# A change to a kernel

A Trainium2 kernel in raw Bass. Each change is traced through the code before it is run; then its result is given, and at the end why.

## The inputs

The reference program's inputs, by name, type and shape:

~~~text
L0_attn_a_x: float32 [2, 1024, 128]
L0_attn_a_w_attn: float32 [128, 384]
L0_attn_a_w_proj: float32 [128, 128]
L0_attn_a_lambda_q1: float32 [4]
L0_attn_a_lambda_q2: float32 [4]
L0_attn_a_lambda_k1: float32 [4]
L0_attn_a_lambda_k2: float32 [4]
L0_attn_a_gamma: float32 [8]
L0_attn_b_Wq: float32 [128, 1024]
L0_attn_b_bq: float32 [1024]
L0_attn_b_Wk: float32 [128, 1024]
L0_attn_b_bk: float32 [1024]
L0_attn_b_Wv: float32 [128, 1024]
L0_attn_b_bv: float32 [1024]
L0_attn_b_Wo: float32 [1024, 128]
L0_attn_b_bo: float32 [128]
L0_ffn_W: float32 [128, 128]
L0_ffn_Wp: float32 [32, 128]
L0_ffn_bp: float32 [32]
L0_ffn_sim: float32 [32, 4]
L0_ffn_temp: float32 [1]
L0_ffn_Wd0: float32 [1, 128]
L0_ffn_Wu0: float32 [128, 1]
L0_ffn_Wd1: float32 [2, 128]
L0_ffn_Wu1: float32 [128, 2]
L0_ffn_Wd2: float32 [4, 128]
L0_ffn_Wu2: float32 [128, 4]
L0_ffn_Wd3: float32 [8, 128]
L0_ffn_Wu3: float32 [128, 8]
~~~

## The kernel

This version passes the check below. Parts that the changes do not touch are left out, as marked.

~~~python
from contextlib import ExitStack
import concourse.bass as bass
from concourse import mybir
F32 = mybir.dt.float32
BF16 = mybir.dt.bfloat16
ALU = mybir.AluOpType
ACT = mybir.ActivationFunctionType
X = mybir.AxisListType.X
P = 128
D = 128
BATCH = 2
T = 1024
NT = T // P
TILES = BATCH * NT
EPS = 1e-5
NEG = -1e30
BIG = 3e38
LAMBDA_INIT = 0.2
A_HD = 4
A_V = 8
GROUPS = 8
TERM_Q = (0, 0, 1, 0, 1, 2)
TERM_K = (0, 1, 0, 2, 1, 0)
M_ROW = len(TERM_Q) * A_HD
H = 16
C = 64
HID = H * C
QKV = 4 * HID
PROJ = 32
E = 4
R_PAD = 8
CLAMP_MAX = 4.605170185988092
FT = 4
class Count:
    def __init__(self, sem, per, first=0):
        self.sem, self.per, self.first, self.n = sem, per, first, 0
    def at(self, it, k):
        return it * self.per + (self.first + k)
# ... lines 39 to 41 left out
    def check(self):
        assert self.n == self.per, (self.sem, self.n, self.per)
def phase_a1(nc, a, loads, x_all, k, t32, rows_q, rows_k, rq, rk, v1, sq):
    S = TILES // FT
    with ExitStack() as ctx:
        sb = lambda n, s, d=F32: ctx.enter_context(nc.sbuf_tensor("a1_" + n, s, d))
        sem = lambda n, per=0: Count(ctx.enter_context(nc.semaphore("a1_" + n)), per)
# ... lines 49 to 52 left out
        ps_t = ctx.enter_context(nc.psum_tensor("a1_ps_t", [P, 2, FT * P], F32))
        ps_qk = ctx.enter_context(nc.psum_tensor("a1_ps_qk", [P, 2, 2, FT * P], F32))
        ps_v = ctx.enter_context(nc.psum_tensor("a1_ps_v", [P, FT * P], F32))
        ps_n = ctx.enter_context(nc.psum_tensor("a1_ps_n", [PROJ, E], F32))
        x_loaded = sem("x_loaded")
        first_loaded = sem("first_loaded")
        loaded = sem("loaded")
        filled = sem("filled")
        stat_step = sem("stat_step", 5)
        rstd_ready = sem("rstd_ready", 1)
# ... lines 63 to 72 left out
        norm_psum = sem("norm_psum", 1)
        block = ctx.enter_context(nc.Block())
        piece = lambda s: slice(s * FT, (s + 1) * FT)
        cols = lambda s: slice(s * FT * P, (s + 1) * FT * P)
        first = ("ident", "w_attn")
        rest = [name for name in loads if name not in first]
        @block.sync
        def _(sp):
            sp.dma_start(x_all[:], a["x"]).then_inc(x_loaded.sem, 16)
            for name in rest[0::2]:
                sp.dma_start(k[name][:], a[name]).then_inc(loaded.sem, 16)
            sp.wait_ge(loaded.sem, 16 * len(rest))
        def parts(eng_ns, eng, step, rows, i, s):
            left = qk[:, i, cols(s)]
            for part in range(3):
                dst = rows[:, part, cols(s)]
                eng_ns.tensor_copy(dst, left).then_inc(step.sem, 1)
                eng.wait_ge(step.sem, step.next(0))
                if part < 2:
                    eng_ns.tensor_tensor(left, left, dst, ALU.subtract).then_inc(step.sem, 1)
                    eng.wait_ge(step.sem, step.next(0))
        @block.vector
        def _(dve):
            nc.vector.memset(k["ones3"][:], 1.0)
            nc.vector.memset(rq[:], 0.0)
            dve.wait_ge(x_loaded.sem, 16)
            layernorm_statistics(nc, dve, stat_step, x_all[:], xn, sq, st, 0)
            dve.wait_ge(rstd_ready.sem, 1)
            for s in range(S):
                nc.vector.tensor_tensor(xn[:, piece(s)], xn[:, piece(s)],
                                        st[:, 3, piece(s)].unsqueeze(2).broadcast_to([P, FT, D]), ALU.mult).then_inc(xn_ready.sem, 1)
            dve.wait_ge(loaded.sem, 16 * len(rest))
            lams = k["lams"]
            nc.vector.tensor_tensor(k["tmp"][:, 0:2, :], lams[:, 0:4:2, :], lams[:, 1:4:2, :], ALU.mult).then_inc(const_step.sem, 1)
            dve.wait_ge(const_step.sem, const_step.next(0))
            nc.vector.tensor_reduce(lams[:, 2, 0:2], k["tmp"][:, 0:2, :], X, ALU.add).then_inc(const_step.sem, 1)
            dve.wait_ge(const_step.sem, const_step.next(0))
            nc.vector.tensor_scalar(t32[:, 4, 0:1], k["temp"][:], CLAMP_MAX, None, ALU.min).then_inc(const_step.sem, 1)
            dve.wait_ge(const_step.sem, const_step.next(0))
            nc.vector.tensor_tensor(t32[:, 0, :], k["sim"][:], k["sim"][:], ALU.mult).then_inc(const_step.sem, 1)
            dve.wait_ge(const_step.sem, const_step.next(0))
            for s in range(S):
                dve.wait_ge(qkv_taken.sem, 3 * s + 1)
                parts(nc.vector, dve, q_step, rows_q, 0, s)
            dve.wait_ge(norm_psum.sem, 1)
            nc.vector.tensor_copy(t32[:, 1, :], ps_n[:]).then_inc(const_step.sem, 1)
            dve.wait_ge(const_step.sem, const_step.next(0))
            dve.wait_ge(norm_ready.sem, 1)
            nc.vector.tensor_scalar(t32[:, 3, :], t32[:, 2, :], 1e-12, None, ALU.max).then_inc(const_step.sem, 1)
            dve.wait_ge(const_step.sem, const_step.next(0))
            nc.vector.reciprocal(t32[:, 5, :], t32[:, 3, :]).then_inc(const_step.sem, 1)
            dve.wait_ge(const_step.sem, const_step.next(0))
            nc.vector.tensor_tensor(t32[:, 0, :], k["sim"][:], t32[:, 5, :], ALU.mult).then_inc(const_step.sem, 1)
            dve.wait_ge(const_step.sem, const_step.next(0))
            dve.wait_ge(exps_done.sem, 2)
            nc.vector.tensor_scalar(k["simn"][:], t32[:, 0, :], t32[:, 4, 1:2], None, ALU.mult).then_inc(const_step.sem, 1)
            dve.wait_ge(const_step.sem, const_step.next(0))
            nc.vector.tensor_tensor(k["tmp"][:, 3, 0:1], lams[:, 0, 0:1], lams[:, 0, 1:2], ALU.subtract).then_inc(const_step.sem, 1)
            dve.wait_ge(const_step.sem, const_step.next(0))
            nc.vector.tensor_scalar(k["lam"][:], k["tmp"][:, 3, 0:1], LAMBDA_INIT, None, ALU.add).then_inc(const_step.sem, 1)
            dve.wait_ge(const_step.sem, const_step.next(0))
            nc.vector.tensor_scalar(k["gamma8"][:], k["gamma"][:], 1.0 - LAMBDA_INIT, None, ALU.mult).then_inc(const_step.sem, 1)
            dve.wait_ge(const_step.sem, const_step.next(0))
            const_step.check()
        @block.gpsimd
        def _(pool):
            nc.gpsimd.memset(k["pw"][:], -0.5).then_inc(filled.sem, 1)
            nc.gpsimd.memset(k["ph"][:], 0.5).then_inc(filled.sem, 1)
            nc.gpsimd.memset(k["ones32"][:], 1.0).then_inc(filled.sem, 1)
            nc.gpsimd.memset(v1[:], 0.0).then_inc(filled.sem, 1)
            pool.wait_ge(filled.sem, 4)
            nc.gpsimd.memset(v1[:, :, :, A_V:A_V + 1], 1.0).then_inc(filled.sem, 1)
            nc.gpsimd.memset(rk[:], 1.0).then_inc(filled.sem, 1)
            pool.wait_ge(filled.sem, 3)
            pool.wait_ge(stat_step.sem, 5)
            nc.gpsimd.tensor_tensor(st[:, 3, :], st[:, 2, :], k["pw"][:, 0:TILES], ALU.pow).then_inc(rstd_ready.sem, 1)
            for s in range(S):
                pool.wait_ge(qkv_taken.sem, 3 * s + 2)
                parts(nc.gpsimd, pool, k_step, rows_k, 1, s)
            pool.wait_ge(const_step.sem, 5)
            nc.gpsimd.tensor_tensor(t32[:, 2, :], t32[:, 1, :], k["ph"][0:PROJ, 0:E], ALU.pow).then_inc(norm_ready.sem, 1)
        @block.scalar
        def _(act):
            for name in first:
                act.dma_start(k[name][:], a[name]).then_inc(first_loaded.sem, 16)
            for name in rest[1::2]:
                act.dma_start(k[name][:], a[name]).then_inc(loaded.sem, 16)
            def copy_xnT(s):
                act.wait_ge(xnT_psum.sem, s + 1)
                nc.scalar.copy(xnT[:, cols(s)], ps_t[:, s % 2]).then_inc(xnT_ready.sem, 1)
            copy_xnT(0)
            act.wait_ge(filled.sem, 5)
            for s in range(S):
                if s + 1 < S:
                    copy_xnT(s + 1)
                act.wait_ge(qkv_psum.sem, 3 * s + 1)
                nc.scalar.activation(qk[:, 0, cols(s)], ps_qk[:, s % 2, 0], ACT.Copy, scale=1.0 / A_HD).then_inc(qkv_taken.sem, 1)
                act.wait_ge(qkv_psum.sem, 3 * s + 2)
                nc.scalar.copy(qk[:, 1, cols(s)], ps_qk[:, s % 2, 1]).then_inc(qkv_taken.sem, 1)
                act.wait_ge(qkv_psum.sem, 3 * s + 3)
                nc.scalar.copy(v1[:, piece(s), :, 0:A_V], ps_v[:].rearrange("p (n v c) -> p n v c", n=FT, c=A_V)).then_inc(qkv_taken.sem, 1)
            act.wait_ge(const_step.sem, 3)
            nc.scalar.activation(k["lams"][:, 0, 0:2], k["lams"][:, 2, 0:2], ACT.Exp).then_inc(exps_done.sem, 1)
            nc.scalar.activation(t32[:, 4, 1:2], t32[:, 4, 0:1], ACT.Exp).then_inc(exps_done.sem, 1)
        @block.tensor
        def _(pe):
            def turn(s):
                pe.wait_ge(xn_ready.sem, s + 1)
                if s >= 2:
                    pe.wait_ge(xnT_ready.sem, s - 1)
                for n in range(FT):
                    last = nc.tensor.transpose(ps_t[:, s % 2, n * P:(n + 1) * P], xn[:, s * FT + n, :], k["ident"][:])
                last.then_inc(xnT_psum.sem, 1)
            pe.wait_ge(first_loaded.sem, 16 * len(first))
            turn(0)
            for s in range(S):
                if s + 1 < S:
                    turn(s + 1)
                pe.wait_ge(xnT_ready.sem, s + 1)
                for i in range(2):
                    if s >= 2:
                        pe.wait_ge(qkv_taken.sem, 3 * (s - 2) + i + 1)
                    nc.tensor.matmul(ps_qk[:, s % 2, i], k["w_attn"][:, i * D:(i + 1) * D], xnT[:, cols(s)],
                                     start=True, stop=True).then_inc(qkv_psum.sem, 1)
                if s >= 1:
                    pe.wait_ge(qkv_taken.sem, 3 * s)
                for n in range(FT):
                    last = nc.tensor.matmul(ps_v[:, n * P:(n + 1) * P], xnT[:, (s * FT + n) * P:(s * FT + n + 1) * P],
                                            k["w_attn"][:, 2 * D:3 * D], start=True, stop=True)
                last.then_inc(qkv_psum.sem, 1)
            pe.wait_ge(filled.sem, 3)
            pe.wait_ge(const_step.sem, 4)
            nc.tensor.matmul(ps_n[:], k["ones32"][:], t32[:, 0, :], start=True, stop=True).then_inc(norm_psum.sem, 1)
def layernorm_statistics(nc, dve, step, x, xn, sq, st, it):
    n = xn.shape[1]
# ... lines 208 to 216 left out
    dve.wait_ge(step.sem, step.next(it))
    nc.vector.tensor_scalar(st[:, 2, :], st[:, 1, :], 1.0 / D, EPS, ALU.mult, ALU.add).then_inc(step.sem, 1)
def phase_a2(nc, rows_q, rows_k, rq, rk, v1, att, k):
    JOBS = BATCH * GROUPS
    with ExitStack() as ctx:
        sb = lambda n, s, d=F32: ctx.enter_context(nc.sbuf_tensor("a2_" + n, s, d))
        sem = lambda n, per=1: Count(ctx.enter_context(nc.semaphore("a2_" + n)), per)
        negm = sb("negm", [P, 2, NT, 4])
        mrows = sb("mrows", [P, NT, P], BF16)
        ex = sb("ex", [P, 3, 4, 512])
        o_sb = sb("o_sb", [P, T])
        rd = sb("rd", [P, NT, 4])
        oh = sb("oh", [P, NT * 2, 2, A_V])
        bias_parts = sb("bias_parts", [P, 3, QKV // P], BF16)
        ps = ctx.enter_context(nc.psum_tensor("a2_ps", [P, 8, 512], F32))
        units = [(t, hh) for t in range(4) for hh in ((0, 1), (2, 3))] + [(t, (hh,)) for t in range(4, NT) for hh in range(4)]
        groups = [(0, sbk) for sbk in range(4)] + [(1, sbk) for sbk in range(NT)]
        U, G = len(units), len(groups)
        STEPS = 4 * G
        ST_SLOTS, ST_BANK, O_BANK, ITEM_BANK = 3, 0, 3, 4
        EARLY, EARLY_ROWS, TURN_ITEM = 5, 3, 6
        DIAGONAL = [at for at, (half, sbk) in enumerate(groups) if sbk * P >= 512 * half]
        masked = sem("masked", len(DIAGONAL))
        ready = sem("ready")
        scaled = sem("scaled", 2)
        bias_step = sem("bias_step", 5)
        bias_moved = ctx.enter_context(nc.semaphore("a2_bias_moved"))
        spread = [ctx.enter_context(nc.semaphore(f"a2_spread{g}")) for g in range(GROUPS)]
        SPREAD = 16 * 2 * 4 * len(TERM_Q)
        item_psum = sem("item_psum")
        item_taken = sem("item_taken")
        split_step = sem("split_step", 5)
        rows_added = sem("rows_added")
        st_psum = sem("st_psum", STEPS)
        exp_done = sem("exp_done", STEPS)
        values_done = sem("values_done", G)
        o_copied = sem("o_copied", 2)
        divided = sem("divided", 2)
        out_step = sem("out_step", 2)
        block = ctx.enter_context(nc.Block())
        def items(n):
            later = [("max", n + 1, u) for u in range(0 if n < 0 else EARLY, U) if n + 1 < JOBS]
            if n >= 1:
                later.insert(min(TURN_ITEM, len(later)), ("turn", n - 1, 0))
            early = [("max", n + 2, u) for u in range(EARLY) if n + 2 < JOBS]
            if n + 1 < JOBS:
                early.insert(min(EARLY_ROWS, len(early)), ("rows", n + 1, 0))
            return later + early
        ITEMS = [item for n in range(-1, JOBS) for item in items(n)] + [("turn", JOBS - 1, 0)]
        number = {item: i for i, item in enumerate(ITEMS)}
        def item_banks(i):
            return ps[:, ITEM_BANK + 2 * (i % 2):ITEM_BANK + 2 * (i % 2) + 2, :].rearrange("p a b -> p (a b)")
        def queries_of(half, sbk):
            lo = max(512 * half, sbk * P)
            return lo, 512 * half + 512
        @block.gpsimd
        def _(pool):
            def split(n):
                pool.wait_ge(item_taken.sem, number[("max", n, U - 1)] + 1)
                if n >= 1:
                    pool.wait_ge(item_psum.sem, number[("rows", n - 1, 0)] + 1)
                dst = mrows[:].rearrange("p n (h r) -> p n h r", h=4)
                for part in range(3):
                    rows = dst[:, :, :, M_ROW + part]
                    nc.gpsimd.tensor_copy(rows, negm[:, n % 2]).then_inc(split_step.sem, 1)
                    pool.wait_ge(split_step.sem, split_step.at(n, 2 * part + 1))
                    if part < 2:
                        nc.gpsimd.tensor_tensor(negm[:, n % 2], negm[:, n % 2], rows, ALU.subtract).then_inc(split_step.sem, 1)
                        pool.wait_ge(split_step.sem, split_step.at(n, 2 * part + 2))
            def mask(n, at):
                pool.wait_ge(exp_done.sem, exp_done.at(n, 4 * at + 4))
                block_diagonal = ex[:, (G * n + at) % 3, :, 0:P]
                nc.gpsimd.affine_select(block_diagonal, block_diagonal, [[0, 4], [1, P]], ALU.is_ge, 0.0, base=0,
                                        channel_multiplier=-1).then_inc(masked.sem, 1)
            def combine(n):
                g, b = n // BATCH, n % BATCH
                pool.wait_ge(divided.sem, divided.at(n, 2))
                nc.gpsimd.tensor_scalar(oh[:, :, 1, :], oh[:, :, 1, :], k["lam"][:], None, ALU.mult).then_inc(out_step.sem, 1)
                pool.wait_ge(out_step.sem, out_step.at(n, 1))
                dst = att[:, b * NT:(b + 1) * NT, g * 2 * A_V:(g + 1) * 2 * A_V].rearrange("p n (v c) -> p n v c", v=2)
                heads = oh[:].rearrange("p (n v) s c -> p n v s c", n=NT)
                nc.gpsimd.tensor_tensor(dst, heads[:, :, :, 0, :], heads[:, :, :, 1, :], ALU.subtract).then_inc(out_step.sem, 1)
            nc.gpsimd.memset(mrows[:], 0.0).then_inc(ready.sem, 1)
            nc.gpsimd.tensor_scalar(k["wqkv"][:, 0, :], k["wqkv"][:, 0, :], 0.125, None, ALU.mult).then_inc(scaled.sem, 1)
            nc.gpsimd.tensor_scalar(k["bias"][0:HID // 32, :], k["bias"][0:HID // 32, :], 0.125, None, ALU.mult).then_inc(scaled.sem, 1)
            pool.wait_ge(scaled.sem, 2)
            for part in range(3):
                nc.gpsimd.tensor_copy(bias_parts[:, part, :], k["bias"][:]).then_inc(bias_step.sem, 1)
                pool.wait_ge(bias_step.sem, bias_step.next(0))
                if part < 2:
                    nc.gpsimd.tensor_tensor(k["bias"][:], k["bias"][:], bias_parts[:, part, :],
                                            ALU.subtract).then_inc(bias_step.sem, 1)
                    pool.wait_ge(bias_step.sem, bias_step.next(0))
            pool.wait_ge(ready.sem, 1)
            split(0)
            for n in range(JOBS):
                for at in DIAGONAL:
                    mask(n, at)
                    if at == 2 and n >= 1:
                        combine(n - 1)
                    if at == 9 and n + 1 < JOBS:
                        split(n + 1)
            combine(JOBS - 1)
            pool.wait_ge(out_step.sem, out_step.at(JOBS - 1, 2))
        @block.sync
        def _(sp):
            def spread_rows(g):
                for h in range(4):
                    src = slice((4 * g + h) * A_HD, (4 * g + h + 1) * A_HD)
                    for t in range(len(TERM_Q)):
                        dst = slice(32 * h + t * A_HD, 32 * h + (t + 1) * A_HD)
                        sp.dma_start(rq[dst, g], rows_q[src, TERM_Q[t]]).then_inc(spread[g], 16)
                        sp.dma_start(rk[dst, g], rows_k[src, TERM_K[t]]).then_inc(spread[g], 16)
            spread_rows(0)
            sp.wait_ge(bias_step.sem, 5)
            for part in range(3):
                sp.dma_start(k["bias3"][part:part + 1].rearrange("p i c -> p (i c)"), bias_parts[:, part, :]).then_inc(bias_moved, 16)
            for g in range(1, GROUPS):
                spread_rows(g)
            sp.wait_ge(bias_moved, 48)
        @block.tensor
        def _(pe):
            def maximum_scores(n, u):
                i = number[("max", n, u)]
                g, b = n // BATCH, n % BATCH
                t, heads = units[u]
                if u == 0 and b == 0:
                    pe.wait_ge(spread[g], SPREAD)
                if i >= 2:
                    pe.wait_ge(item_taken.sem, i - 1)
                dst = item_banks(i)
                width = (t + 1) * P
                for at, hh in enumerate(heads):
                    r = slice(32 * hh, 32 * hh + 32)
                    for c in range(0, width, 512):
                        w = min(512, width - c)
                        nc.tensor.matmul(dst[:, 512 * at + c:512 * at + c + w], rq[r, g, b, t * P:(t + 1) * P], rk[r, g, b, c:c + w],
                                         start=True, stop=c + w < width)
                for at, hh in enumerate(heads):
                    c = 512 * at + t * P
                    last = nc.tensor.matmul(dst[:, c:c + P], k["ident_b"][:], k["mask"][:], start=False, stop=True)
                last.then_inc(item_psum.sem, 1)
            def maximum_rows(n):
                i = number[("rows", n, 0)]
                pe.wait_ge(item_taken.sem, i - 1)
                pe.wait_ge(split_step.sem, split_step.at(n, 5))
                for t in range(NT):
                    last = nc.tensor.matmul(item_banks(i)[:, t * P:(t + 1) * P], mrows[:, t, :], k["ident_b"][:], start=True, stop=True)
                last.then_inc(item_psum.sem, 1)
            def turn(n):
                i = number[("turn", n, 0)]
                pe.wait_ge(item_taken.sem, i - 1)
                pe.wait_ge(o_copied.sem, o_copied.at(n, 2))
                for t in range(NT):
                    last = nc.tensor.transpose(item_banks(i)[:, t * P:(t + 1) * P], o_sb[:, t * P:(t + 1) * P], k["ident"][:])
                last.then_inc(item_psum.sem, 1)
            def item(kind, n, u):
                if kind == "max":
                    maximum_scores(n, u)
                elif kind == "rows":
                    maximum_rows(n)
                else:
                    turn(n)
            def scores(n, at, hh):
                g, b = n // BATCH, n % BATCH
                half, sbk = groups[at]
                s = STEPS * n + 4 * at + hh
                if at == 0 and hh == 0:
                    pe.wait_ge(rows_added.sem, n + 1)
                if s >= ST_SLOTS:
                    pe.wait_ge(exp_done.sem, s - ST_SLOTS + 1)
                r = slice(32 * hh, 32 * hh + 32)
                lo, hi = queries_of(half, sbk)
                dst = ps[:, ST_BANK + s % ST_SLOTS]
                nc.tensor.matmul(dst[:, 0:hi - lo], rk[r, g, b, sbk * P:(sbk + 1) * P], rq[r, g, b, lo:hi],
                                 start=True, stop=True).then_inc(st_psum.sem, 1)
            def values(n, at):
                g, b = n // BATCH, n % BATCH
                half, sbk = groups[at]
                pe.wait_ge(exp_done.sem, exp_done.at(n, 4 * at + 4))
                if at in DIAGONAL:
                    pe.wait_ge(masked.sem, masked.at(n, DIAGONAL.index(at) + 1))
                if sbk == 0 and (n >= 1 or half == 1):
                    pe.wait_ge(o_copied.sem, 2 * n + half)
                lo, hi = queries_of(half, sbk)
                for hh in range(4):
                    last = nc.tensor.matmul(ps[32 * hh:32 * hh + 32, O_BANK, lo - 512 * half:512],
                                            v1[:, b * NT + sbk, 2 * g + hh // 2, :], ex[:, (G * n + at) % 3, hh, 0:hi - lo],
                                            start=sbk == 0, stop=sbk == (3 if half == 0 else NT - 1))
                last.then_inc(values_done.sem, 1)
            pe.wait_ge(ready.sem, 1)
            for kind, job, u in items(-1):
                item(kind, job, u)
            for n in range(JOBS):
                todo = items(n)
                given = 0
                for at in range(G):
                    for hh in range(4):
                        scores(n, at, hh)
                        while given < len(todo) and given * STEPS < (4 * at + hh + 1) * len(todo):
                            if todo[given][0] == "turn" and at < 2:
                                break
# ... lines 419 to 422 left out
                    elif n >= 1:
                        values(n - 1, G - 1)
            values(JOBS - 1, G - 1)
            turn(JOBS - 1)
        @block.scalar
        def _(act):
            def copy_o(n, half):
                act.wait_ge(values_done.sem, values_done.at(n, 4 if half == 0 else G))
                if n >= 1:
                    act.wait_ge(item_psum.sem, number[("turn", n - 1, 0)] + 1)
                nc.scalar.copy(o_sb[:, 512 * half:512 * half + 512], ps[:, O_BANK]).then_inc(o_copied.sem, 1)
            for n in range(JOBS):
                for at, (half, sbk) in enumerate(groups):
                    for hh in range(4):
                        s = STEPS * n + 4 * at + hh
                        act.wait_ge(st_psum.sem, s + 1)
                        if G * n + at >= 3 and hh == 0:
                            act.wait_ge(values_done.sem, G * n + at - 2)
                        lo, hi = queries_of(half, sbk)
                        nc.scalar.activation(ex[:, (G * n + at) % 3, hh, 0:hi - lo], ps[:, ST_BANK + s % ST_SLOTS, 0:hi - lo],
                                             ACT.Exp).then_inc(exp_done.sem, 1)
                    if at == 0 and n >= 1:
                        copy_o(n - 1, 1)
                    if at == 4:
                        copy_o(n, 0)
            copy_o(JOBS - 1, 1)
        @block.vector
        def _(dve):
            def maximum(n, u):
                i = number[("max", n, u)]
                t, heads = units[u]
                dve.wait_ge(item_psum.sem, i + 1)
                if u == 0 and n >= 2:
                    dve.wait_ge(split_step.sem, split_step.at(n - 2, 5))
                src = item_banks(i).rearrange("p (h c) -> p h c", h=len(heads))[:, :, 0:(t + 1) * P]
                nc.vector.tensor_reduce(negm[:, n % 2, t, heads[0]:heads[-1] + 1], src, X, ALU.max,
                                        negate=True).then_inc(item_taken.sem, 1)
            def add_rows(n):
                g, b = n // BATCH, n % BATCH
                i = number[("rows", n, 0)]
                dve.wait_ge(item_psum.sem, i + 1)
                nc.vector.tensor_tensor(rq[:, g, b, :], rq[:, g, b, :], item_banks(i), ALU.add).then_inc(item_taken.sem, 1)
                dve.wait_ge(item_taken.sem, i + 1)
                dve.sem_inc(rows_added.sem, 1)
            def divide(n):
                i = number[("turn", n, 0)]
                dve.wait_ge(item_psum.sem, i + 1)
                if n >= 1:
                    dve.wait_ge(out_step.sem, out_step.at(n - 1, 2))
                o = item_banks(i).rearrange("p (a c) -> p a c", c=32)
                d = rd[:].rearrange("p n h -> p (n h)")
                nc.vector.reciprocal(d, o[:, :, A_V]).then_inc(divided.sem, 1)
                dve.wait_ge(divided.sem, divided.at(n, 1))
                nc.vector.tensor_tensor(oh[:].rearrange("p n s c -> p (n s) c"), o[:, :, 0:A_V],
                                        d.unsqueeze(2).broadcast_to([P, NT * 4, A_V]), ALU.mult).then_inc(divided.sem, 1)
                dve.wait_ge(divided.sem, divided.at(n, 2))
                dve.sem_inc(item_taken.sem, 1)
            def item(kind, n, u):
                if kind == "max":
                    maximum(n, u)
                elif kind == "rows":
                    add_rows(n)
                else:
                    divide(n)
            for n in range(-1, JOBS):
                for kind, job, u in items(n):
                    item(kind, job, u)
            divide(JOBS - 1)
def phase_a3(nc, x_all, att, w_proj, ident, gamma8):
    S = TILES // FT
    HV = D // A_V
    with ExitStack() as ctx:
        sb = lambda n, s, d=F32: ctx.enter_context(nc.sbuf_tensor("a3_" + n, s, d))
        sem = lambda n, per: Count(ctx.enter_context(nc.semaphore("a3_" + n)), per)
# ... lines 497 to 500 left out
        ps_t = ctx.enter_context(nc.psum_tensor("a3_ps_t", [P, TILES * P], F32))
        ps_o = ctx.enter_context(nc.psum_tensor("a3_ps_o", [P, TILES, D], F32))
# ... lines 503 to 508 left out
        added = sem("added", S)
        block = ctx.enter_context(nc.Block())
        piece = lambda s: slice(s * FT, (s + 1) * FT)
        heads = lambda s: slice(s * FT * HV, (s + 1) * FT * HV)
        cols = lambda s: slice(s * FT * P, (s + 1) * FT * P)
        @block.vector
        def _(dve):
            a = att[:].rearrange("p n (h c) -> p (n h) c", c=A_V)
            nc.vector.tensor_tensor(sq[:], a, a, ALU.mult).then_inc(stat_step.sem, 1)
            dve.wait_ge(stat_step.sem, 1)
            nc.vector.tensor_reduce(ms[:, 0, :], sq[:], X, ALU.add).then_inc(stat_step.sem, 1)
            dve.wait_ge(stat_step.sem, 2)
            nc.vector.tensor_scalar(ms[:, 1, :], ms[:, 0, :], 1.0 / A_V, EPS, ALU.mult, ALU.add).then_inc(stat_step.sem, 1)
            dve.wait_ge(root_ready.sem, 1)
            nc.vector.reciprocal(ms[:, 3, :], ms[:, 2, :]).then_inc(stat_step.sem, 1)
            dve.wait_ge(stat_step.sem, 4)
            for s in range(S):
                nc.vector.tensor_tensor(nrm[:, heads(s)], a[:, heads(s)],
                                        ms[:, 3, heads(s)].unsqueeze(2).broadcast_to([P, FT * HV, A_V]), ALU.mult).then_inc(scaled.sem, 1)
                dve.wait_ge(scaled.sem, 2 * s + 1)
                nc.vector.tensor_tensor(nrm[:, heads(s)], nrm[:, heads(s)],
                                        gamma8[:].unsqueeze(1).broadcast_to([P, FT * HV, A_V]), ALU.mult).then_inc(scaled.sem, 1)
            for s in range(S):
                dve.wait_ge(o_psum.sem, s + 1)
                nc.vector.tensor_tensor(x_all[:, piece(s)], ps_o[:, piece(s)], x_all[:, piece(s)], ALU.add).then_inc(added.sem, 1)
            dve.wait_ge(added.sem, S)
        @block.scalar
        def _(act):
            act.wait_ge(stat_step.sem, 3)
            nc.scalar.activation(ms[:, 2, :], ms[:, 1, :], ACT.Sqrt).then_inc(root_ready.sem, 1)
            for s in range(S):
                act.wait_ge(nT_psum.sem, s + 1)
                nc.scalar.copy(nT[:, cols(s)], ps_t[:, cols(s)]).then_inc(nT_ready.sem, 1)
        @block.tensor
        def _(pe):
            for s in range(S):
                pe.wait_ge(scaled.sem, 2 * s + 2)
                for n in range(s * FT, (s + 1) * FT):
                    last = nc.tensor.transpose(ps_t[:, n * P:(n + 1) * P],
                                               nrm[:, n * HV:(n + 1) * HV, :].rearrange("p h c -> p (h c)"), ident[:])
                last.then_inc(nT_psum.sem, 1)
            for s in range(S):
                pe.wait_ge(nT_ready.sem, s + 1)
                for n in range(s * FT, (s + 1) * FT):
                    last = nc.tensor.matmul(ps_o[:, n, :], nT[:, n * P:(n + 1) * P], w_proj[:], start=True, stop=True)
                last.then_inc(o_psum.sem, 1)
def phase_f(nc, tag, x_all, k, out_dram):
    S = TILES // FT
    with ExitStack() as ctx:
        sb = lambda n, s, d=F32: ctx.enter_context(nc.sbuf_tensor(f"{tag}_{n}", s, d))
        sem = lambda n, per: Count(ctx.enter_context(nc.semaphore(f"{tag}_{n}")), per)
# ... lines 560 to 569 left out
        ps_a = ctx.enter_context(nc.psum_tensor(f"{tag}_ps_a", [P, TILES * P], F32))
        ps_b = ctx.enter_context(nc.psum_tensor(f"{tag}_ps_b", [P, TILES * P], F32))
# ... lines 572 to 586 left out
        exp_done = sem("exp_done", 1)
# ... lines 588 to 592 left out
        stored = ctx.enter_context(nc.semaphore(f"{tag}_stored"))
# ... lines 594 to 598 left out
        def _(dve):
            row = lambda i: r1[:, i, :]
            bc = lambda i: r1[:, i, :].unsqueeze(2).broadcast_to([P, TILES, E])
            layernorm_statistics(nc, dve, stat_step, x_all[:], xn, sq, st, 0)
            dve.wait_ge(rstd_ready.sem, 1)
            for s in range(S):
                nc.vector.tensor_tensor(xn[:, piece(s)], xn[:, piece(s)],
                                        st[:, 3, piece(s)].unsqueeze(2).broadcast_to([P, FT, D]), ALU.mult).then_inc(xn_ready.sem, 1)
            for s in range(S):
                dve.wait_ge(p_psum.sem, s + 1)
                nc.vector.tensor_scalar(pr[:, 0, cols(s)], ps_b[0:PROJ, cols(s)], k["bp"][:], None, ALU.add).then_inc(pr_ready.sem, 1)
                dve.wait_ge(pr_ready.sem, 2 * s + 1)
                nc.vector.tensor_tensor(pr[:, 1, cols(s)], pr[:, 0, cols(s)], pr[:, 0, cols(s)], ALU.mult).then_inc(pr_ready.sem, 1)
            dve.wait_ge(l_psum.sem, 1)
            nc.vector.tensor_copy(lg[:, :, 0:E + 1], ps_l[:, :, 0:E + 1]).then_inc(route_step.sem, 1)
            dve.wait_ge(route_step.sem, route_step.next(0))
            dve.wait_ge(norm_ready.sem, 1)
            nc.vector.tensor_scalar(row(0), row(7), 1e-12, None, ALU.max).then_inc(route_step.sem, 1)
            dve.wait_ge(route_step.sem, route_step.next(0))
            nc.vector.reciprocal(row(1), row(0)).then_inc(route_step.sem, 1)
            dve.wait_ge(route_step.sem, route_step.next(0))
            nc.vector.tensor_tensor(g[:, 0], lg[:, :, 0:E], bc(1), ALU.mult).then_inc(route_step.sem, 1)
            dve.wait_ge(route_step.sem, route_step.next(0))
            nc.vector.tensor_reduce(row(2), g[:, 0], X, ALU.max).then_inc(route_step.sem, 1)
            dve.wait_ge(route_step.sem, route_step.next(0))
            nc.vector.tensor_tensor(g[:, 1], g[:, 0], bc(2), ALU.subtract).then_inc(route_step.sem, 1)
            dve.wait_ge(exp_done.sem, 1)
            route_step.next(0)
            nc.vector.tensor_reduce(row(3), g[:, 2], X, ALU.add).then_inc(route_step.sem, 1)
            dve.wait_ge(route_step.sem, route_step.next(0))
            nc.vector.reciprocal(row(4), row(3)).then_inc(route_step.sem, 1)
            dve.wait_ge(route_step.sem, route_step.next(0))
            nc.vector.tensor_tensor(g[:, 3], g[:, 2], bc(4), ALU.mult).then_inc(route_step.sem, 1)
            dve.wait_ge(route_step.sem, route_step.next(0))
            nc.vector.tensor_reduce(row(5), g[:, 3], X, ALU.max).then_inc(route_step.sem, 1)
            dve.wait_ge(route_step.sem, route_step.next(0))
            nc.vector.tensor_tensor(g[:, 4], g[:, 3], bc(5), ALU.is_equal).then_inc(route_step.sem, 1)
            dve.wait_ge(route_step.sem, route_step.next(0))
            nc.vector.tensor_tensor(g[:, 5], g[:, 4], k["rank4"][:].unsqueeze(1).broadcast_to([P, TILES, E]), ALU.mult).then_inc(route_step.sem, 1)
            dve.wait_ge(route_step.sem, route_step.next(0))
            nc.vector.tensor_reduce(row(6), g[:, 5], X, ALU.max).then_inc(route_step.sem, 1)
            dve.wait_ge(route_step.sem, route_step.next(0))
            nc.vector.tensor_tensor(g[:, 4], g[:, 5], bc(6), ALU.is_equal).then_inc(route_step.sem, 1)
            dve.wait_ge(route_step.sem, route_step.next(0))
            nc.vector.tensor_tensor(g[:, 5], g[:, 4], g[:, 3], ALU.mult).then_inc(route_step.sem, 1)
            dve.wait_ge(route_step.sem, route_step.next(0))
            route_step.check()
            nc.vector.tensor_tensor(down[:].rearrange("p n e r -> p (n e) r"),
                                    ps_d.rearrange("p n (e r) -> p (n e) r", e=E),
                                    g[:, 5].rearrange("p n e -> p (n e)").unsqueeze(2)
                                    .broadcast_to([P, TILES * E, R_PAD]), ALU.mult).then_inc(chosen.sem, 1)
            for s in range(S):
                dve.wait_ge(o_psum.sem, s + 1)
                nc.vector.tensor_tensor(x_all[:, piece(s)], ps_o[:, piece(s)], x_all[:, piece(s)], ALU.add).then_inc(added.sem, 1)
            dve.wait_ge(added.sem, S)
        @block.gpsimd
        def _(pool):
            pool.wait_ge(stat_step.sem, 5)
            nc.gpsimd.tensor_tensor(st[:, 3, :], st[:, 2, :], k["pw"][:, 0:TILES], ALU.pow).then_inc(rstd_ready.sem, 1)
            pool.wait_ge(route_step.sem, 1)
            nc.gpsimd.tensor_tensor(r1[:, 7, :], lg[:, :, E], k["ph"][:, 0:TILES], ALU.pow).then_inc(norm_ready.sem, 1)
        @block.scalar
        def _(act):
            for s in range(S):
                act.wait_ge(xnT_psum.sem, s + 1)
                nc.scalar.copy(xnT[:, cols(s)], ps_a[:, cols(s)]).then_inc(xnT_ready.sem, 1)
            act.wait_ge(route_step.sem, 6)
            nc.scalar.activation(g[:, 2], g[:, 1], ACT.Exp).then_inc(exp_done.sem, 1)
            for s in range(S):
                act.wait_ge(dT_psum.sem, s + 1)
                nc.scalar.copy(downT[:, cols(s)], ps_a[0:E * R_PAD, cols(s)]).then_inc(dT_ready.sem, 1)
        @block.tensor
        def _(pe):
            for s in range(S):
                pe.wait_ge(xn_ready.sem, s + 1)
                for n in range(s * FT, (s + 1) * FT):
                    last = nc.tensor.transpose(ps_a[:, tile(n)], xn[:, n, :], k["ident"][:])
                last.then_inc(xnT_psum.sem, 1)
            for s in range(S):
                pe.wait_ge(xnT_ready.sem, s + 1)
                nc.tensor.matmul(ps_b[0:PROJ, cols(s)], k["wpT"][:], xnT[:, cols(s)], start=True, stop=True).then_inc(p_psum.sem, 1)
            for n in range(TILES):
                nc.tensor.matmul(ps_d[:, n, :], xnT[:, tile(n)], k["wdT"][:], start=True, stop=True)
            for n in range(TILES):
                if n % FT == 0:
                    pe.wait_ge(pr_ready.sem, 2 * (n // FT) + 2)
                nc.tensor.matmul(ps_l[:, n, 0:E], pr[:, 0, tile(n)], k["simn"][:], start=True, stop=True)
                last = nc.tensor.matmul(ps_l[:, n, E:E + 1], pr[:, 1, tile(n)], k["ones32"][:, 0:1], start=True, stop=True)
            last.then_inc(l_psum.sem, 1)
            for n in range(TILES):
                nc.tensor.matmul(ps_o[:, n, :], xnT[:, tile(n)], k["wT"][:], start=n % FT == 0, stop=False)
            pe.wait_ge(chosen.sem, 1)
            for s in range(S):
                for n in range(s * FT, (s + 1) * FT):
                    last = nc.tensor.transpose(ps_a[0:E * R_PAD, tile(n)], down[:, n].rearrange("p e r -> p (e r)"), k["ident"][:])
                last.then_inc(dT_psum.sem, 1)
            for s in range(S):
                pe.wait_ge(dT_ready.sem, s + 1)
                for n in range(s * FT, (s + 1) * FT):
                    last = nc.tensor.matmul(ps_o[:, n, :], downT[:, tile(n)], k["wu"][:], start=False, stop=n % FT == FT - 1)
                last.then_inc(o_psum.sem, 1)
        if out_dram is not None:
            @block.sync
            def _(sp):
                for s in range(S):
                    sp.wait_ge(added.sem, s + 1)
                    sp.dma_start(out_dram[:, piece(s), :], x_all[:, piece(s), :]).then_inc(stored, 16)
                sp.wait_ge(stored, 16 * S)
def phase_b(nc, x_all, k):
    ROWS = 4
    FIRST = C // 2
    CH = ([(0, j, FIRST) for j in range(0, FIRST, ROWS)] + [(0, j, C - j) for j in range(FIRST, C, ROWS)]
          + [(1, j, FIRST - j) for j in range(0, FIRST, ROWS)])
    N = len(CH)
    BEGIN = (0, 16)
    AHEAD = 4
    P_SLOTS, EV_SLOTS = 8, 4
    IB = P // H
    Q_BANK, T_BANK, V_BANK, ACC_BANK = 0, 1, 2, 4
    HALF = HID // 2
    FINISH0_AT, FINISH1_AT, PROJECT_AT, RESIDUAL_AT = 18, 2, 4, 6
    XT_AT, KEY_AT, KEY_TAKEN_AT = 5, (7, 9), (8, 10)
    HJ_AT, SCAN_AT = (13, 15), (14, 16)
    Q1_AT, Q0_AT, V1_AT, V0_AT = 11, 19, 16, 23
    with ExitStack() as ctx:
        sb = lambda n, s, d=F32: ctx.enter_context(nc.sbuf_tensor("b_" + n, s, d))
        sem = lambda n, per: Count(ctx.enter_context(nc.semaphore("b_" + n)), per)
# ... lines 726 to 738 left out
        ps = ctx.enter_context(nc.psum_tensor("b_ps", [P, 8, 512], F32))
# ... lines 740 to 755 left out
        exp_done = sem("exp_done", N)
# ... lines 757 to 779 left out
        def values(c):
            j0 = CH[c][1]
            bank, j = V_BANK + j0 // FIRST, j0 % FIRST
            return ps[:, bank, j * H:(j + ROWS) * H].rearrange("p (j h) -> p j h", h=H)
        @block.vector
        def _(dve):
# ... lines 786 to 824 left out
            def tile(it, buf, first, last):
                for c in range(N):
# ... lines 827 to 830 left out
                    if c == 0:
                        dve.wait_ge(v_psum.sem, v_psum.at(it, 2))
                    dve.wait_ge(exp_done.sem, exp_done.at(it, c + 1))
                    if c >= EV_SLOTS or not first:
                        dve.wait_ge(ev_summed.sem, ev_summed.at(it, c - EV_SLOTS + 1))
# ... lines 836 to 866 left out
            dve.wait_ge(added.sem, TILES)
        @block.gpsimd
        def _(pool):
            def shift(it, c):
                half = CH[c][0]
                pool.wait_ge(product.sem, product.at(it, c + 1))
                if c in BEGIN:
                    pool.wait_ge(m_step.sem, m_step.at(it, 3 * half + 3))
                pc = chunk(p_ring, c)
                nc.gpsimd.tensor_tensor(pc, pc, over_rows(m[:, half].rearrange("p i h -> p (i h)"), c),
                                        ALU.subtract).then_inc(shifted.sem, 1)
            def tile(it, buf, first, last):
                for c in range(N):
                    shift(it, c)
            pool.wait_ge(stat_step.sem, 5)
            nc.gpsimd.tensor_tensor(st[:, 3, :], st[:, 2, :], k["pw"][:, 0:TILES], ALU.pow).then_inc(rstd_ready.sem, 1)
            all_tiles(pool, tile)
        @block.scalar
        def _(act):
            def take_xt(it, buf):
                nc.scalar.copy(xt[:, buf], xnT[:, bass.ds(it * P, P)]).then_inc(xt_ready.sem, 1)
            def take_key(it, buf, part):
                act.wait_ge(key_psum.sem, key_psum.at(it, part + 1))
                nc.scalar.copy(key[:, buf, part * FIRST:(part + 1) * FIRST, :].rearrange("p j h -> p (j h)"),
                               ps[:, T_BANK]).then_inc(key_taken.sem, 1)
            def tile(it, buf, first, last):
                for c in range(N):
                    act.wait_ge(shifted.sem, shifted.at(it, c + 1))
                    pc = chunk_flat(p_ring, c)
                    nc.scalar.activation(pc, pc, ACT.Exp).then_inc(exp_done.sem, 1)
                    if not last and c == XT_AT:
                        take_xt(it + 1, 1 - buf)
                    if not last and c in KEY_TAKEN_AT:
                        take_key(it + 1, 1 - buf, KEY_TAKEN_AT.index(c))
            for s in range(TILES // FT):
                act.wait_ge(xnT_psum.sem, s + 1)
                nc.scalar.copy(xnT[:, s * FT * P:(s + 1) * FT * P], ps[:, ACC_BANK + s]).then_inc(xnT_ready.sem, 1)
            act.wait_ge(xnT_ready.sem, TILES // FT)
            take_xt(0, 0)
            for part in range(2):
                take_key(0, 0, part)
            all_tiles(act, tile)
        @block.tensor
        def _(pe):
            def linear(bank, buf, i, half):
                cols = slice(half * HALF, (half + 1) * HALF)
                nc.tensor.matmul(ps[:, bank], xt[:, buf], k["wqkv"][:, i, cols], start=True, stop=False)
                return nc.tensor.matmul(ps[:, bank], k["ones3"][:], k["bias3"][:, i, cols], start=False, stop=True)
            def queries(it, buf, half):
                if half == 1:
# ... lines 917 to 932 left out
            def add_up(ring, bank, c):
                half, j0, n = CH[c]
                rows = chunk(ring, c)
                for r in reversed(range(ROWS)) if n == ROWS else range(ROWS):
                    j = j0 + r
                    valid = min(FIRST, C - FIRST * half - j)
                    for b in range(0, valid, IB):
                        hi = min(valid, b + IB)
                        width = (hi - b) * H
                        last = nc.tensor.matmul(ps[0:width, bank, b // IB * P:(b // IB + 1) * P],
                                                rows[:, r, b:hi].rearrange("p i h -> p (i h)"), k["ident"][:],
                                                start=j == 0 and b == 0, stop=n == ROWS and r == 0 and hi == valid,
                                                is_transpose=True, skip_group_check=True)
                return last
            def project(it):
                pe.wait_ge(finish_step.sem, finish_step.at(it, 4))
                for i in range(HID // P):
                    last = nc.tensor.matmul(ps[:, T_BANK, 0:D], oT[:, i // 4, i % 4 * P:(i % 4 + 1) * P], k["wo"][:, i, :],
                                            start=i == 0, stop=i == HID // P - 1)
                last.then_inc(o_psum.sem, 1)
            def tile(it, buf, first, last):
                for c in range(N):
                    half = CH[c][0]
                    if c in BEGIN and not first:
                        pe.wait_ge(finish_step.sem, finish_step.at(it - 1, 2 * half + 2))
                    pe.wait_ge(exp_done.sem, exp_done.at(it, c + 1))
                    add_up(p_ring, ACC_BANK + 2 * half + 1, c).then_inc(p_summed.sem, 1)
                    if not first and c == PROJECT_AT:
# ... lines 961 to 981 left out
            for s in range(TILES // FT):
                pe.wait_ge(xn_ready.sem, s + 1)
                for n in range(FT):
                    last = nc.tensor.transpose(ps[:, ACC_BANK + s, n * P:(n + 1) * P], xn[:, s * FT + n, :], k["ident"][:])
                last.then_inc(xnT_psum.sem, 1)
            pe.wait_ge(xt_ready.sem, 1)
# ... lines 988 to 997 left out
def build(nc, a, out):
    with ExitStack() as ctx, ExitStack() as ctx_a:
        sb = lambda n, s, d=F32: ctx.enter_context(nc.sbuf_tensor(n, s, d))
        sb_a = lambda n, s, d=F32: ctx_a.enter_context(nc.sbuf_tensor(n, s, d))
        x_all = sb("x_all", [P, TILES, D])
        k = {}
        for name, shape, dt in (
            ("ident", [P, P], F32), ("wT", [P, D], F32), ("wpT", [P, PROJ], F32), ("wdT", [P, E * R_PAD], F32),
            ("wu", [E * R_PAD, D], F32), ("bp", [PROJ, 1], F32), ("sim", [PROJ, E], F32), ("temp", [PROJ, 1], F32),
            ("rank4", [P, E], F32), ("wqkv", [P, 4, HID], F32), ("bo", [P, D], F32), ("wo", [P, HID // P, D], F32),
            ("reset_max", [P, HID // 2], BF16), ("reset_min", [P, HID // 2], BF16),
        ):
            k[name] = sb("k_" + name, shape, dt)
        loads = list(k)
        for name, shape in (("pw", [P, 64]), ("ph", [P, 64]), ("ones32", [PROJ, PROJ]), ("simn", [PROJ, E]), ("lam", [P, 1]),
                            ("gamma8", [P, A_V]), ("tmp", [P, 4, A_HD])):
            k[name] = sb("k_" + name, shape)
        k["ones3"] = sb("ones3", [3, P], BF16)
        k["bias3"] = sb("bias3", [3, 4, HID], BF16)
        t32 = sb("t32", [PROJ, 6, E])
        for name, shape, dt in (
            ("w_attn", [P, 3 * D], F32), ("w_proj", [P, D], F32), ("ident_b", [P, P], BF16), ("mask", [P, P], BF16),
            ("mask_t", [P, P], BF16),
            ("bias", [P, QKV // P], F32), ("lams", [P, 4, A_HD], F32), ("gamma", [P, A_V], F32),
        ):
            k[name] = sb_a("k_" + name, shape, dt)
            loads.append(name)
        rows_q = sb_a("rows_q", [P, 3, BATCH * T], BF16)
        rows_k = sb_a("rows_k", [P, 3, BATCH * T], BF16)
        rq = sb_a("rq", [P, GROUPS, BATCH, T], BF16)
        rk = sb_a("rk", [P, GROUPS, BATCH, T], BF16)
        v1 = sb_a("v1", [P, TILES, GROUPS * 2, 32])
        att = sb_a("att", [P, TILES, D])
        phase_a1(nc, a, loads, x_all, k, t32, rows_q, rows_k, rq, rk, v1, att)
        phase_a2(nc, rows_q, rows_k, rq, rk, v1, att, k)
        phase_a3(nc, x_all, att, k["w_proj"], k["ident"], k["gamma8"])
        ctx_a.close()
        phase_f(nc, "f1", x_all, k, None)
        phase_b(nc, x_all, k)
        phase_f(nc, "f2", x_all, k, out)
def kernel(**inputs):
    import ml_dtypes
    import numpy as np
    import concourse.bacc as bacc
    from concourse.bass_utils import run_bass_kernel_spmd as run
    i = {n: np.asarray(v) for n, v in inputs.items()}
    A, B, F = "L0_attn_a_", "L0_attn_b_", "L0_ffn_"
    bf = ml_dtypes.bfloat16
    rows = lambda v, n=P: np.ascontiguousarray(np.broadcast_to(v, (n,) + v.shape))
    x = i[A + "x"]
    column = np.arange(HID).reshape(H, C)
    by_query = column[:, ::-1].T.reshape(HID)
    by_key = column.T.reshape(HID)
    arrays = {
        "x": x, "w_attn": i[A + "w_attn"], "w_proj": i[A + "w_proj"],
        "lams": rows(np.stack([i[A + "lambda_q1"], i[A + "lambda_k1"], i[A + "lambda_q2"], i[A + "lambda_k2"]])),
        "gamma": rows(i[A + "gamma"]),
        "wT": i[F + "W"].T, "wpT": i[F + "Wp"].T, "bp": i[F + "bp"][:, None], "sim": i[F + "sim"],
# ... lines 1056 to 1080 left out
    for name, v in arrays.items():
        v = np.ascontiguousarray(v)
        feeds[f"in_{name}"] = v
        args[name] = nc.dram_tensor(f"in_{name}", v.shape, mybir.dt.from_np(v.dtype), kind="ExternalInput").ap()
    args["x"] = args["x"].rearrange("b (n p) d -> p (b n) d", p=P)
    out = nc.dram_tensor("out", x.shape, F32, kind="ExternalOutput").ap()
# ... lines 1087 to 1090 left out
~~~

## The check

Each version is built for the chip and then run in the instruction-level simulator with its race detector on. The run must end, and the outputs must be finite and agree with the reference within bounds. A version can fail by a data race, a semaphore race, a deadlock, NaN or inf, wrong values, a read of memory that it has not written, or a refusal by the build. The simulator fills memory that was never written with NaN and refuses most reads of bytes that still belong to an earlier tile.

## Change 1, to the kernel above

~~~diff
--- before.py
+++ after.py
@@ -142,8 +142,11 @@
             nc.gpsimd.memset(v1[:], 0.0).then_inc(filled.sem, 1)
             pool.wait_ge(filled.sem, 4)
             nc.gpsimd.memset(v1[:, :, :, A_V:A_V + 1], 1.0).then_inc(filled.sem, 1)
-            nc.gpsimd.memset(rk[:], 1.0).then_inc(filled.sem, 1)
-            pool.wait_ge(filled.sem, 3)
+            nc.gpsimd.memset(rk[:], 0.0).then_inc(filled.sem, 1)
+            pool.wait_ge(filled.sem, 6)
+            for h in range(4):
+                nc.gpsimd.memset(rk[32 * h:32 * h + 32, :, h, :], 1.0).then_inc(filled.sem, 1)
+            pool.wait_ge(filled.sem, 10)
             pool.wait_ge(stat_step.sem, 5)
             nc.gpsimd.tensor_tensor(st[:, 3, :], st[:, 2, :], k["pw"][:, 0:TILES], ALU.pow).then_inc(rstd_ready.sem, 1)
             for s in range(S):
@@ -241,8 +244,9 @@
         scaled = sem("scaled", 2)
         bias_step = sem("bias_step", 5)
         bias_moved = ctx.enter_context(nc.semaphore("a2_bias_moved"))
-        spread = [ctx.enter_context(nc.semaphore(f"a2_spread{g}")) for g in range(GROUPS)]
-        SPREAD = 16 * 2 * 4 * len(TERM_Q)
+        queries_spread = [ctx.enter_context(nc.semaphore(f"a2_queries_spread{g}")) for g in range(GROUPS)]
+        keys_spread = [ctx.enter_context(nc.semaphore(f"a2_keys_spread{slot}")) for slot in range(3)]
+        SPREAD = 16 * 4 * len(TERM_Q)
         item_psum = sem("item_psum")
         item_taken = sem("item_taken")
         split_step = sem("split_step", 5)
@@ -320,19 +324,31 @@
             pool.wait_ge(out_step.sem, out_step.at(JOBS - 1, 2))
         @block.sync
         def _(sp):
-            def spread_rows(g):
+            def spread_queries(g):
                 for h in range(4):
                     src = slice((4 * g + h) * A_HD, (4 * g + h + 1) * A_HD)
-                    for t in range(len(TERM_Q)):
-                        dst = slice(32 * h + t * A_HD, 32 * h + (t + 1) * A_HD)
-                        sp.dma_start(rq[dst, g], rows_q[src, TERM_Q[t]]).then_inc(spread[g], 16)
-                        sp.dma_start(rk[dst, g], rows_k[src, TERM_K[t]]).then_inc(spread[g], 16)
-            spread_rows(0)
+                    for t, part in enumerate(TERM_Q):
+                        sp.dma_start(rq[32 * h + t * A_HD:32 * h + (t + 1) * A_HD, g], rows_q[src, part]).then_inc(queries_spread[g], 16)
+            def spread_keys(n):
+                g, b = n // BATCH, n % BATCH
+                if n >= 3:
+                    sp.wait_ge(exp_done.sem, exp_done.at(n - 3, STEPS))
+                for h in range(4):
+                    src = slice((4 * g + h) * A_HD, (4 * g + h + 1) * A_HD)
+                    for t, part in enumerate(TERM_K):
+                        sp.dma_start(rk[32 * h + t * A_HD:32 * h + (t + 1) * A_HD, n % 3, h],
+                                     rows_k[src, part, b * T:(b + 1) * T]).then_inc(keys_spread[n % 3], 16)
+            spread_keys(0)
+            spread_queries(0)
+            spread_keys(1)
             sp.wait_ge(bias_step.sem, 5)
             for part in range(3):
                 sp.dma_start(k["bias3"][part:part + 1].rearrange("p i c -> p (i c)"), bias_parts[:, part, :]).then_inc(bias_moved, 16)
+            spread_keys(2)
             for g in range(1, GROUPS):
-                spread_rows(g)
+                spread_queries(g)
+            for n in range(3, JOBS):
+                spread_keys(n)
             sp.wait_ge(bias_moved, 48)
         @block.tensor
         def _(pe):
@@ -341,16 +357,17 @@
                 g, b = n // BATCH, n % BATCH
                 t, heads = units[u]
                 if u == 0 and b == 0:
-                    pe.wait_ge(spread[g], SPREAD)
+                    pe.wait_ge(queries_spread[g], SPREAD)
+                if u == 0:
+                    pe.wait_ge(keys_spread[n % 3], SPREAD * (n // 3 + 1))
                 if i >= 2:
                     pe.wait_ge(item_taken.sem, i - 1)
                 dst = item_banks(i)
                 width = (t + 1) * P
                 for at, hh in enumerate(heads):
-                    r = slice(32 * hh, 32 * hh + 32)
                     for c in range(0, width, 512):
                         w = min(512, width - c)
-                        nc.tensor.matmul(dst[:, 512 * at + c:512 * at + c + w], rq[r, g, b, t * P:(t + 1) * P], rk[r, g, b, c:c + w],
+                        nc.tensor.matmul(dst[:, 512 * at + c:512 * at + c + w], rq[:, g, b, t * P:(t + 1) * P], rk[:, n % 3, hh, c:c + w],
                                          start=True, stop=c + w < width)
                 for at, hh in enumerate(heads):
                     c = 512 * at + t * P
@@ -385,10 +402,9 @@
                     pe.wait_ge(rows_added.sem, n + 1)
                 if s >= ST_SLOTS:
                     pe.wait_ge(exp_done.sem, s - ST_SLOTS + 1)
-                r = slice(32 * hh, 32 * hh + 32)
                 lo, hi = queries_of(half, sbk)
                 dst = ps[:, ST_BANK + s % ST_SLOTS]
-                nc.tensor.matmul(dst[:, 0:hi - lo], rk[r, g, b, sbk * P:(sbk + 1) * P], rq[r, g, b, lo:hi],
+                nc.tensor.matmul(dst[:, 0:hi - lo], rk[:, n % 3, hh, sbk * P:(sbk + 1) * P], rq[:, g, b, lo:hi],
                                  start=True, stop=True).then_inc(st_psum.sem, 1)
             def values(n, at):
                 g, b = n // BATCH, n % BATCH
@@ -1025,7 +1041,7 @@
         rows_q = sb_a("rows_q", [P, 3, BATCH * T], BF16)
         rows_k = sb_a("rows_k", [P, 3, BATCH * T], BF16)
         rq = sb_a("rq", [P, GROUPS, BATCH, T], BF16)
-        rk = sb_a("rk", [P, GROUPS, BATCH, T], BF16)
+        rk = sb_a("rk", [P, 3, 4, T], BF16)
         v1 = sb_a("v1", [P, TILES, GROUPS * 2, 32])
         att = sb_a("att", [P, TILES, D])
         phase_a1(nc, a, loads, x_all, k, t32, rows_q, rows_k, rq, rk, v1, att)
~~~

### Trace

1. Hunks in order.
- Pool block of `phase_a1`: `rk` is cleared to 0.0, then 1.0 goes into partitions `32*h..32*h+31` of plane `h`; the `filled` waits become 6 and 10.
- Semaphores of `phase_a2`: the eight `spread` give way to eight `queries_spread` and three `keys_spread`; `SPREAD` becomes 16·4·6 = 384.
- SP block: `spread_rows` is split into `spread_queries(g)` and `spread_keys(n)`; the latter waits on `exp_done` from n = 3 and writes slot `n % 3`.
- `maximum_scores`: two waits; operands `rq[:, g, b, ...]` and `rk[:, n % 3, hh, ...]` on 128 partitions.
- `scores`: the same operand change.
- `build`: `rk` goes from `[P, 8, 2, T]` to `[P, 3, 4, T]`, BF16.

2. Space and names. `rk` was 8·2·1024·2 = 32768 bytes a partition and is now 3·4·1024·2 = 24576, so SBUF use falls. The semaphores of `phase_a2` grow by three, to 26, against the 256 on the core, of which some are reserved. The variable `r` is removed from both matmul helpers, and no remaining printed line in them uses it.

3. Fill counts. Pool increments `filled` for `pw`, `ph`, `ones32`, `v1` (4), then the `v1` ones column (5) and the `rk` zeros (6). `pool.wait_ge(filled.sem, 6)` needs all six, since nothing else increments `filled`. The four strip fills bring it to 10, and `pool.wait_ge(filled.sem, 10)` needs all of them. Can a strip of ones land before the zeros beneath it? The wait for 6 sits between them. The readers `act.wait_ge(filled.sem, 5)` and `pe.wait_ge(filled.sem, 3)` remain; the new increments come only after 6, so they add no new way to meet either wait. The fills are SBUF memsets over [32, 3, 1024], starting at partitions 0, 32, 64, 96, within Pool's reach.

4. What every byte of `rk` holds. In plane h, partitions outside 32h..32h+31 are 0 in all three slots, and inside they are 1.0. `spread_keys` writes `32*h + t*4` to `+4` for t = 0..5, that is rows 32h..32h+23. Rows 32h+24..31 keep 1.0 through every reuse of a slot. No byte is unwritten. Source `rows_k[src, part, b*T:(b+1)*T]` is [4, 1024] and so is the destination. The last case, g = 7, h = 3, takes source partitions 124..127, in bounds.

5. Are the sums unchanged with K = 128? For head hh, the rows of other heads meet zeros in plane hh. `rq` is finite everywhere: `memset(rq[:], 0.0)` came first, then the row DMAs. In its own strip, rows 0..23 give the six term products. Rows 24..31 of `rq` are 0 while maxima are formed, so the ones add 0. After `add_rows(n)`, rows 24..26 hold the three parts of the negated maximum, and plane hh multiplies them by 1. The other heads' maxima lie at 32h+24.. in other strips and meet 0. Does any maximum of job n run after `add_rows(n)`? `items(n-1)` puts max(n, 5..23) before rows(n), and max(n, 0..4) came one job earlier; so no.

6. Operand legality. In `maximum_scores` the stationary is [128, 128], the moving [128, w ≤ 512], the output [128, w] at column 512·at + c: one bank per matmul. For t = 7, w runs 512 and 512. `scores` writes at most 512 columns. Start flags and banks are unchanged, and the mask matmul still adds after them on the same partitions. Both operands are BF16 in SBUF starting at partition 0.

7. Keys arriving in time. SP issues keys 0, queries 0, keys 1, waits for `bias_step` 5, then the bias moves, keys 2, queries 1..7, keys 3..15. PE's `items(-1)` needs max(0, ·) and max(1, 0..4): keys 0, queries 0, keys 1, all ahead of the `bias_step` wait. Pool reaches `bias_step` 5 before `split(0)`, so it does not wait on PE for that. Job 0 later needs max(2, 0): queries 1 and keys 2, both ahead of the wait of keys 3.

8. The `keys_spread` counts. Each job issues 4·6 = 24 DMAs of 16, total 384. Job 0 waits slot 0 for 384, job 3 for 768, job 15 for 384·6 = 2304. The Trainium skill warns that two transfers in flight on one semaphore can let a count pass early. Can job 3's increments help meet job 0's wait? Job 3's DMAs follow `sp.wait_ge(exp_done.sem, exp_done.at(0, 48))`, value 48. An exp of job 0 follows `scores(0, ...)`, which follows `rows_added` 1, which follows every maximum of job 0, and PE passed the 384 wait at u = 0 before those. So all of job 0's increments landed before any of job 3's was issued. The same chain holds for 15 against 12. Each job has exactly one u = 0 item: max(0,0) and max(1,0) in `items(-1)`, max(n+2,0) in `items(n)` for n = 0..13.

9. Slot reuse. Readers of slot 0 for job 0 are its maxima and its 48 score matmuls. `exp_done` 48 means ACT finished all 48 exps, each after `act.wait_ge(st_psum.sem, s + 1)`, so the score matmuls are done. The maxima are ordered through `item_psum`, DVE, `item_taken` and `split_step`/`rows_added`. So neither kind is still reading when the new DMAs start. The jobs live together during job n are n, n+1 (later maxima) and n+2 (early maxima): three distinct residues.

10. Does the new wait close a cycle? In job n, PE stops at max(n+2, 0) for keys n+2, which need `exp_done.at(n-1, 48)`. For a middle job, `items(n)` has 19 later maxima plus one turn ahead of it, index 20 of 26; `20 * 48 < step * 26` first holds at step 37. PE has by then issued scores of step 36 in job n, which waited for `exp_done` 48n + 34. That already exceeds 48n = `exp_done.at(n-1, 48)`. SP is therefore released, and only DMA latency remains. SP's key transfers are in job order and its earlier waits are for older jobs or for `bias_step` 5 (step 7), so nothing ahead blocks it. For n = 0 the key is 2, with no such wait. Lines 419 to 422 are left out, but the bound rests on printed `scores` waits.

11. The query side. `queries_spread[g]` totals 24·16 = 384 = `SPREAD`, and PE waits at u = 0, b = 0. Job 2g+1 comes later on PE, so it needs no second wait. `add_rows(n)` rewrites `rq[:, g, b, :]` after the maxima; scores wait for `rows_added` n+1. Max(1) reads `rq[:, 0, 1]` while `add_rows(0)` writes `rq[:, 0, 0]`: disjoint bytes. SP's end waits only for `bias_moved`, yet PE waits for every query and key transfer before the block ends.

12. Weighing. No fault was found on the printed lines. The riskiest new access is the DMA of `spread_keys(n)` over slot `n % 3` while PE works ahead; it is closed by `sp.wait_ge(exp_done.sem, exp_done.at(n - 3, STEPS))`, and step 10 shows that wait cannot hold PE for ever. What remains is the unseen lines and any semaphore limit below 2304, which the Trainium skill does not state. The version is expected to pass.

Verdict before the run: it passes the check (chance of passing: 90 in 100).

### Result

The version passed the check. It also gave the right result on a Trainium2 chip.

## Why change 1 passed

A near version failed with a data race:

~~~text
RaceCondition: Serialization hazard (Pool instruction with Q7 core 0 writing SBUF partitions 32-47 then Pool instruction with Q7 core 2 writing SBUF partitions 32-47): the earlier instruction is Pool instruction #12 and engine Pool is only synchronized with Pool instructions through #10 when the current instruction issues; two Q7 cores both reading, or both writing, the same 16 SBUF partitions at the same time can corrupt data and hang the Pool engine (seen on trn2 hardware). Make the Pool engine wait for the earlier instruction's completion before it issues the current one.
Earlier instruction:
[cut]
~~~

From that version to this one:

~~~diff
--- before.py
+++ after.py
@@ -147,5 +147,5 @@
             for h in range(4):
                 nc.gpsimd.memset(rk[32 * h:32 * h + 32, :, h, :], 1.0).then_inc(filled.sem, 1)
-            pool.wait_ge(filled.sem, 3)
+            pool.wait_ge(filled.sem, 10)
             pool.wait_ge(stat_step.sem, 5)
             nc.gpsimd.tensor_tensor(st[:, 3, :], st[:, 2, :], k["pw"][:, 0:TILES], ALU.pow).then_inc(rstd_ready.sem, 1)
~~~

The place that could most easily have broken is Pool's own stream. The change adds four fills, `nc.gpsimd.memset(rk[32 * h:32 * h + 32, :, h, :], 1.0)`, that start at partitions 0, 32, 64 and 96. Since a Pool compute instruction counts its Q7 cores from the operand's start partition, core 0 serves partitions 32-47 in the h = 1 fill, while in an instruction starting at partition 0 those belong to core 2.

`pool.wait_ge(filled.sem, 10)` makes Pool wait for all six earlier fills and all four strips before its `pow` on `st`. The near version differs only there: it had `pool.wait_ge(filled.sem, 3)`, already met after the wait for 6, so nothing held the `pow` back until the strips were done. Its message names core 0 writing partitions 32-47 and then core 2 writing the same ones, with Pool synchronized only through #10 when #12 was the earlier instruction. The earlier one is likely the h = 1 strip and the later the `pow` into `st[:, 3, :]`; the message's instructions are cut.

The different tensors do not matter: the message's rule is about two cores on the same 16 partitions. `pool.wait_ge(filled.sem, 6)` likewise separates the zeros from the strips. `pool.wait_ge(stat_step.sem, 5)` counts only the statistics' increments, so it covers no fill.

The trace in hindsight. The forecast was right, but the deciding hazard was only half seen. Step 3 found that the wait for 10 needs all ten fills, yet treated the matter as bytes and order of values; it never asked which Q7 core serves a strip starting at partition 32, nor what Pool issues next. Step 12 therefore misplaces the risk: "The riskiest new access is the DMA of `spread_keys(n)` over slot `n % 3`"; the near run shows that the strip fills before the `pow` were a risk it did not name.

Step 10's numbers hold: 19 later maxima plus a turn, index 20 of 26, first at step 37. Its end rested partly on left-out lines. The pass settles, in the simulator, the doubts on slot reuse and on a semaphore count of 2304.

To carry over. When Pool instructions are added whose operands start at a partition other than 0, check that Pool waits for their completion before a later Pool instruction in which a different Q7 core reads, or writes, the same 16 partitions as they do (both reading, or both writing), even in another tensor, because the Q7 cores are counted from the start partition.
